# Attention: draining the weighted-value PSUM accumulator into the output staging buffers on VectorE instead of ScalarE

A Trainium2 kernel in raw Bass, reviewed for correctness before it was run.

## The reference

~~~python
import numpy as np
import jax
import jax.numpy as jnp
def _softmax(x, axis=-1):
    return jax.nn.softmax(x, axis=axis)
def _gelu(x):
    return jax.nn.gelu(x, approximate=True)
def _silu(x):
    return jax.nn.silu(x)
def _sigmoid(x):
    return jax.nn.sigmoid(x)
def _layernorm(x, axis=-1, eps=1e-05):
    m = jnp.mean(x, axis=axis, keepdims=True)
    v = jnp.var(x, axis=axis, keepdims=True)
    return (x - m) / jnp.sqrt(v + eps)
def _scatter_add(tgt, idx, src, axis=0):
    return tgt.at[idx].add(src)
def _segment_sum(src, seg, n):
    return jax.ops.segment_sum(src, seg, n)
kernel_name = 'mk_seq_postln_d1_jaxref_r4_68da40'
def setup_inputs(seed: int=0):
    np.random.seed(seed)
    _w = jnp.asarray
    def _L0_attn_setup():
        import jax, jax.numpy as jnp
        from jax import lax
        import numpy as np
        import math
        EMBED_DIM = 256
        NUM_HEADS = 16
        REDUCTION = 2
        key = jax.random.key(seed)
        ks = jax.random.split(key, 11)
        B, N, C = (2, 1024, EMBED_DIM)
        s = 1.0 / math.sqrt(C)
        return {'x': jax.random.normal(ks[0], (B, N, C), jnp.float32), 'q_w': jax.random.normal(ks[1], (C, C), jnp.float32) * s, 'q_b': jax.random.normal(ks[2], (C,), jnp.float32) * s, 'k_w': jax.random.normal(ks[3], (C, C), jnp.float32) * s, 'k_b': jax.random.normal(ks[4], (C,), jnp.float32) * s, 'v_w': jax.random.normal(ks[5], (C, C), jnp.float32) * s, 'v_b': jax.random.normal(ks[6], (C,), jnp.float32) * s, 'conv_w': jax.random.normal(ks[7], (C, 1, 3), jnp.float32) * 0.5, 'conv_b': jax.random.normal(ks[8], (C,), jnp.float32) * 0.1, 'out_w': jax.random.normal(ks[9], (C, C), jnp.float32) * s, 'out_b': jax.random.normal(ks[10], (C,), jnp.float32) * s}
    _L0_attn_in = _L0_attn_setup()
    def _L0_ffn_setup():
        import jax, jax.numpy as jnp
        import numpy as np
        B, S, H, F, G = (8, 512, 256, 1024, 128)
        EPS = 1e-05
        def _dequant(q, scales, g):
            K, N = q.shape
            w = (q.astype(jnp.float32) - 128.0).reshape(K // g, g, N) * scales[:, None, :]
            return w.reshape(K, N)
        key = jax.random.key(seed)
        ks = jax.random.split(key, 8)
        x = jax.random.normal(ks[0], (B, S, H), dtype=jnp.float32)
        ln_gamma = jnp.ones((H,), jnp.float32)
        ln_beta = jnp.zeros((H,), jnp.float32)
        fc1_q = jax.random.randint(ks[1], (H, F), 0, 64, dtype=jnp.int32)
        fc2_q = jax.random.randint(ks[2], (F, H), 0, 64, dtype=jnp.int32)
        fc1_scales = jax.random.uniform(ks[3], (H // G, F), jnp.float32) * 0.02 + 0.001
        fc2_scales = jax.random.uniform(ks[4], (F // G, H), jnp.float32) * 0.02 + 0.001
        fc1_bias = jax.random.normal(ks[5], (F,), jnp.float32) * 0.02
        fc2_bias = jax.random.normal(ks[6], (H,), jnp.float32) * 0.02
        return {'x': x, 'ln_gamma': ln_gamma, 'ln_beta': ln_beta, 'fc1_q': fc1_q, 'fc1_scales': fc1_scales, 'fc1_bias': fc1_bias, 'fc2_q': fc2_q, 'fc2_scales': fc2_scales, 'fc2_bias': fc2_bias}
    _L0_ffn_in = _L0_ffn_setup()
    _d = {'L0_attn_x': _L0_attn_in['x'], 'L0_attn_q_w': _L0_attn_in['q_w'], 'L0_attn_q_b': _L0_attn_in['q_b'], 'L0_attn_k_w': _L0_attn_in['k_w'], 'L0_attn_k_b': _L0_attn_in['k_b'], 'L0_attn_v_w': _L0_attn_in['v_w'], 'L0_attn_v_b': _L0_attn_in['v_b'], 'L0_attn_conv_w': _L0_attn_in['conv_w'], 'L0_attn_conv_b': _L0_attn_in['conv_b'], 'L0_attn_out_w': _L0_attn_in['out_w'], 'L0_attn_out_b': _L0_attn_in['out_b'], 'L0_ffn_ln_gamma': _L0_ffn_in['ln_gamma'], 'L0_ffn_ln_beta': _L0_ffn_in['ln_beta'], 'L0_ffn_fc1_q': _L0_ffn_in['fc1_q'], 'L0_ffn_fc1_scales': _L0_ffn_in['fc1_scales'], 'L0_ffn_fc1_bias': _L0_ffn_in['fc1_bias'], 'L0_ffn_fc2_q': _L0_ffn_in['fc2_q'], 'L0_ffn_fc2_scales': _L0_ffn_in['fc2_scales'], 'L0_ffn_fc2_bias': _L0_ffn_in['fc2_bias']}
    _x0 = _d['L0_attn_x']
    _d['L0_attn_x'] = jax.random.normal(jax.random.fold_in(jax.random.key(seed), 1), (8, 2048, 256), dtype=_x0.dtype)
    del _x0
    return _d
def reference(L0_attn_x, L0_attn_q_w, L0_attn_q_b, L0_attn_k_w, L0_attn_k_b, L0_attn_v_w, L0_attn_v_b, L0_attn_conv_w, L0_attn_conv_b, L0_attn_out_w, L0_attn_out_b, L0_ffn_ln_gamma, L0_ffn_ln_beta, L0_ffn_fc1_q, L0_ffn_fc1_scales, L0_ffn_fc1_bias, L0_ffn_fc2_q, L0_ffn_fc2_scales, L0_ffn_fc2_bias):
    def _L0_attn_ref(x, q_w, q_b, k_w, k_b, v_w, v_b, conv_w, conv_b, out_w, out_b):
        import jax, jax.numpy as jnp
        from jax import lax
        import numpy as np
        import math
        EMBED_DIM = 256
        NUM_HEADS = 16
        REDUCTION = 2
        B, N, C = x.shape
        H = NUM_HEADS
        D = C // H
        scale = 1.0 / math.sqrt(D)
        q = x @ q_w.T + q_b
        xd = jnp.transpose(x, (0, 2, 1))
        xd = lax.conv_general_dilated(xd, conv_w, window_strides=(REDUCTION,), padding=[(1, 1)], feature_group_count=C, dimension_numbers=('NCH', 'OIH', 'NCH'))
        xd = xd + conv_b[None, :, None]
        xd = jnp.transpose(xd, (0, 2, 1))
        k = xd @ k_w.T + k_b
        v = xd @ v_w.T + v_b
        Nk = k.shape[1]
        q = q.reshape(B, N, H, D).transpose(0, 2, 1, 3)
        k = k.reshape(B, Nk, H, D).transpose(0, 2, 1, 3)
        v = v.reshape(B, Nk, H, D).transpose(0, 2, 1, 3)
        att = jnp.einsum('bhnd,bhmd->bhnm', q, k) * scale
        att = jax.nn.softmax(att, axis=-1)
        out = jnp.einsum('bhnm,bhmd->bhnd', att, v)
        out = out.transpose(0, 2, 1, 3).reshape(B, N, C)
        return out @ out_w.T + out_b
    def _L0_ffn_ref(x, ln_gamma, ln_beta, fc1_q, fc1_scales, fc1_bias, fc2_q, fc2_scales, fc2_bias):
        import jax, jax.numpy as jnp
        import numpy as np
        B, S, H, F, G = (8, 512, 256, 1024, 128)
        EPS = 1e-05
        def _dequant(q, scales, g):
            K, N = q.shape
            w = (q.astype(jnp.float32) - 128.0).reshape(K // g, g, N) * scales[:, None, :]
            return w.reshape(K, N)
        residual = x
        mu = jnp.mean(x, axis=-1, keepdims=True)
        var = jnp.mean(jnp.square(x - mu), axis=-1, keepdims=True)
        h = (x - mu) * jax.lax.rsqrt(var + EPS) * ln_gamma + ln_beta
        hf = h.reshape(-1, H)
        w1 = _dequant(fc1_q, fc1_scales, G)
        y = hf @ w1 + fc1_bias
        y = jax.nn.silu(y)
        w2 = _dequant(fc2_q, fc2_scales, G)
        z = y @ w2 + fc2_bias
        return residual + 0.5 * z.reshape(residual.shape)
    x = L0_attn_x
    x = _layernorm(x + _L0_attn_ref(x, L0_attn_q_w, L0_attn_q_b, L0_attn_k_w, L0_attn_k_b, L0_attn_v_w, L0_attn_v_b, L0_attn_conv_w, L0_attn_conv_b, L0_attn_out_w, L0_attn_out_b), axis=-1)
    x = _layernorm(x + _L0_ffn_ref(x, L0_ffn_ln_gamma, L0_ffn_ln_beta, L0_ffn_fc1_q, L0_ffn_fc1_scales, L0_ffn_fc1_bias, L0_ffn_fc2_q, L0_ffn_fc2_scales, L0_ffn_fc2_bias), axis=-1)
    return x
_drawn_inputs = setup_inputs
def setup_inputs(seed=0):
    import zlib
    import numpy as np
    out = dict(_drawn_inputs(seed))
    spreads = {'L0_ffn_ln_gamma': (1.0, 0.2), 'L0_ffn_ln_beta': (0.0, 0.1)}
    factors = {'L0_attn_q_b': 26.569,
     'L0_attn_k_b': 200.0,
     'L0_attn_v_b': 3.293,
     'L0_attn_conv_b': 2.745,
     'L0_attn_out_b': 2.714,
     'L0_ffn_fc1_bias': 63.989,
     'L0_ffn_fc2_bias': 200.0}
    for name, (base, spread) in spreads.items():
        noise = np.random.default_rng([zlib.crc32(name.encode()), seed]).standard_normal(out[name].shape)
        drawn = base * np.exp(spread * noise) if base else spread * noise
        out[name] = jnp.asarray(drawn.astype(out[name].dtype))
    for name, factor in factors.items():
        out[name] = (out[name] * factor).astype(out[name].dtype)
    return out
~~~

## The kernel before

This version passed the check below.

Parts that the change does not touch are left out, as marked.

~~~python
from contextlib import ExitStack
import concourse.bass as bass
from concourse import mybir
F32 = mybir.dt.float32
F32R = mybir.dt.float32r
I32 = mybir.dt.int32
ALU = mybir.AluOpType
ACT = mybir.ActivationFunctionType
AX = mybir.AxisListType
P = 128
B, N, C = 8, 2048, 256
H, D = 16, 16
NK = N // 2
F = 1024
QB = 512
NB = B * N // QB
BPB = N // QB
CC = C // P
FC = F // P
TT = QB // P
KB = QB // 2
KT = NK // P
G = 4
HG = H // G
KROWS = 3 * D
HALF = P // 2
VC = 2 * D
DEN = NB * H // P
STEPS = G * KT
LEAD = 14
EARLY = 5
EPS = 1e-5
QB_C, KB_C, VB_C, CB_C, GA_C, BE_C, CW_C, B1_C = 0, 2, 4, 6, 8, 10, 12, 18
NCOLS = B1_C + FC
OB_R, B2_R, S1_R, S2_R = 0, C, 2 * C, 2 * C + CC * F
NROWS = S2_R + FC * C
def build_layer(nc, x, x_c, wq_t, wk_t, wv_t, wo_t, w1_q, w2_q, cols, rows, out):
    x_blk = x.rearrange("(n t p) c -> n p t c", t=TT, p=P)
    out_blk = out.rearrange("(n t p) c -> n p t c", t=TT, p=P)
    scratch = lambda name, shape: nc.dram_tensor(name, shape, F32, kind="Internal").ap()
    q_hi_d, q_lo_d = scratch("q_hi_d", [NB, C, QB]), scratch("q_lo_d", [NB, C, QB])
    k_hi_d, k_lo_d = scratch("k_hi_d", [B, C, NK]), scratch("k_lo_d", [B, C, NK])
    v_d = scratch("v_d", [B, P, G, KT * HG * D])
    x_cols = x_c.rearrange("b (c p) n -> b p c n", p=P)
    o_d = scratch("o_d", [NB, H, VC, QB])
# ... lines 46 to 48 left out
    with ExitStack() as whole:
        keep = lambda name, shape, dt=F32: whole.enter_context(nc.sbuf_tensor(name, shape, dt))
# ... lines 51 to 60 left out
        with ExitStack() as until_finish:
            room = lambda name, shape, dt=F32: until_finish.enter_context(nc.sbuf_tensor(name, shape, dt, side="right"))
            q_s = [room(f"q_s{g}", [P, 2, QB], F32R) for g in range(G)]
            k_s = [room(f"k_s{g}", [P, 2, NK], F32R) for g in range(G)]
            v_s = [room(f"v_s{g}", [P, KT, HG, VC]) for g in range(G)]
            q_loaded = [until_finish.enter_context(nc.semaphore(f"q_loaded{g}")) for g in range(G)]
            kv_loaded = [until_finish.enter_context(nc.semaphore(f"kv_loaded{g}")) for g in range(G)]
            w_int, w_s = room("w_int", [P, CC, F], I32), room("w_s", [P, CC, F])
            w1_f = room("w1_f", [P, CC, F])
            first_ps = [until_finish.enter_context(nc.psum_tensor(f"first_ps{i}", [P, 2, NK // 2], F32)) for i in range(2)]
            half_max = [room(f"half_max{i}", [P, 2, 2 * TT, 2]) for i in range(2)]
            first_mm, first_used = (until_finish.enter_context(nc.semaphore(n)) for n in ("first_mm", "first_used"))
            w_loaded = until_finish.enter_context(nc.semaphore("w_loaded"))
            with ExitStack() as until_attention:
                wq, wk, wv = (until_attention.enter_context(nc.sbuf_tensor(n, [P, CC, C], F32, side="right")) for n in ("wq", "wk", "wv"))
                project(nc, locals())
            two = range(2)
            mark = lambda name: whole.enter_context(nc.semaphore(name))
# ... lines 79 to 92 left out
def stage(nc):
    ctx = ExitStack()
    sb = lambda name, shape, dt=F32: ctx.enter_context(nc.sbuf_tensor(name, shape, dt))
    ps = lambda name, shape: ctx.enter_context(nc.psum_tensor(name, shape, F32))
    sem = lambda name: ctx.enter_context(nc.semaphore(name))
# ... lines 98 to 133 left out
def project(nc, e):
# ... lines 135 to 140 left out
    with ctx:
# ... lines 142 to 168 left out
        ST = 5 * 16
        CU = 2 * CC
# ... lines 171 to 285 left out
        @block.scalar
        def _(act):
            def products_out(b, j):
                m, i = BPB * b + j, j % 2
                act.wait_ge(lo_up, 1 + 2 * m)
                for h in range(CC):
                    act.wait_ge(q_mm, 1 + CC * m + h + 1 + CC)
                    nc.scalar.activation(q_f[i][:, h, :], q_ps[h][:, :], ACT.Identity,
                                         bias=qb_scaled[:, h:h + 1], scale=float(D) ** -0.5).then_inc(q_up, 1)
                act.wait_ge(k_mm, m + 1)
                for h in range(CC):
                    nc.scalar.activation(k_f[i][:, h, :], k_ps[:, h, :], ACT.Identity,
                                         bias=col[:, KB_C + h:KB_C + h + 1]).then_inc(k_up, 1)
                act.wait_ge(stored[i], 1 + BPB * ST // 2 * b + ST * (j // 2))
                act.wait_ge(v_mm, 1 + m + 2)
                nc.scalar.activation(v_f[i][:, :, :, :].rearrange("p g t x -> p t g x"),
                                     v_ps[:, :, :].rearrange("p t (g x) -> p t g x", g=G), ACT.Copy).then_inc(v_up, 2)
            act.sem_inc(q_up, CC)
            act.wait_ge(qb_up, 1)
            each_block(act, products_out)
        @block.vector
        def _(dve):
# ... lines 308 to 386 left out
def attention(nc, e):
# ... lines 388 to 399 left out
    with ctx:
        two, groups = range(2), range(G)
        RING = 3
        probs = [sb(f"probs{i}", [P, HG, QB]) for i in two]
        SQ = 32
        neg_max = [sb(f"neg_max{i}", [P, SQ], F32R) for i in two]
        max_row = [sb(f"max_row{i}", [P, SQ]) for i in two]
        o_sb = [sb(f"o_sb{i}", [P, QB]) for i in two]
        dens = [sb(f"dens{k}", [P, QB]) for k in range(DEN - 1)]
        score_ps = [ps(f"score_ps{i}", [P, QB]) for i in range(RING)]
        pv_ps = ps("pv_ps", [P, QB])
        m_loaded = [sem(f"m_loaded{g}") for g in groups]
        o_stored = [sem(f"o_stored{i}") for i in two]
        maxed, blank, row_up = (sem(n) for n in ("maxed", "neg_max_blank", "row_up"))
        scored, exped, pv_done, o_up = (sem(n) for n in ("scored", "exped", "pv_done", "o_up"))
        den_loaded, rden_up, rden_stored = sem("early_den_loaded"), sem("early_rden_up"), sem("early_rden_stored")
        begun = sem("sp_begun2")
        w_up, w_used, b1_mm, b1_up = sem("w_up"), sem("w_used"), sem("b1_mm"), sem("b1_up")
        QL, KVL, ML, OS = 6 * 16, 7 * 16, 2 * (P // SQ) * 16, 16
        half_rows = range(2)
        LD = (1 + 2 * CC) * 16
        ROWS_AT = STEPS - 7
        warm = sb("warm", [P, 1])
        FIRSTS = 2 * STEPS * NB
        TURN = (2 * KT - 1 - LEAD) % KT
        SKIP = 1
        def bank(s, u):
            return score_ps[(4 * s + u) % RING]
        assert (4 * STEPS + SKIP) % RING == 0
        block = ctx.enter_context(nc.Block())
        @block.sync
        def _(sp):
            def load_max(n, g):
                sp.wait_ge(row_up, 1 + G * n + g + 1)
                sp.wait_ge(begun, 1)
                for h in half_rows:
                    at = h * HALF + KROWS
                    row = q_s[g][at:at + 1, :, :].rearrange("p a (t q) -> p (a t) q", t=TT)
                    for k in range(P // SQ):
                        square = max_row[g % 2][k * SQ + h * 2 * TT:k * SQ + (h + 1) * 2 * TT, :]
                        sp.dma_start(row[:, :, k * SQ:(k + 1) * SQ].bitcast(F32), square).then_inc(m_loaded[g], 16)
            def one_block(n, refill, next_kv):
                for g in groups:
                    if refill and next_kv is None:
                        sp.wait_ge(scored, 4 * (STEPS * n + KT * (g + 1)))
                        sp.wait_ge(begun, 1)
                        load_q(sp, e, n + 1, g)
                    elif refill:
                        sp.wait_ge(pv_done, STEPS * n + KT * (g + 1) + 2)
                        sp.wait_ge(begun, 1)
                        load_kv(sp, e, next_kv, g)
                    if not refill and g == G - 2:
                        sp.wait_ge(rden_up, 1)
                        sp.dma_start(all_rdens[0], dens[0][:, :]).then_inc(rden_stored, 16)
                        sp.wait_ge(rden_stored, 16)
                        for i in two:
                            load_rden(sp, e, i, i)
                    sp.wait_ge(o_up, 1 + G * n + g + 1)
                    sp.wait_ge(begun, 1)
                    heads = o_d[n][g * HG:(g + 1) * HG, :, :].rearrange("h c t -> (h c) t")
                    sp.dma_start(heads, o_sb[g % 2][:, :]).then_inc(o_stored[g % 2], 16)
                    if g + 2 < G:
                        load_max(n, g + 2)
                    elif refill:
                        load_max(n + 1, g + 2 - G)
                    if refill and next_kv is not None:
                        sp.wait_ge(kv_loaded[g], KVL * (next_kv + 1))
                        sp.wait_ge(begun, 1)
                        load_q(sp, e, n + 1, g)
            sp.sem_inc(begun, 1)
            for given in (*o_stored, *m_loaded, o_up, row_up, ht_mm, hlo_up, r1_up, x1b_up, hid_up):
                sp.sem_inc(given, 1)
            load_max(0, 0)
            for g in groups[2:]:
                load_kv(sp, e, 0, g)
                load_q(sp, e, 0, g)
            load_max(0, 1)
            with sp.Fori(0, B - 1) as b:
                for j in range(BPB):
                    one_block(BPB * b + j, True, b + 1 if j == BPB - 1 else None)
            for j in range(BPB - 1):
                one_block(BPB * (B - 1) + j, True, None)
            for i in two:
                sp.wait_ge(o_stored[i], 1 + OS * (DEN - 1) * P // H * G // 2)
            for k in range(DEN - 1):
                sp.dma_start(dens[k][:, :], all_dens[k]).then_inc(den_loaded, 16)
            for i in two:
                load_rows(sp, e, i, i)
            one_block(NB - 1, False, None)
            sp.wait_ge(rden_up, DEN - 1)
            for k in range(1, DEN - 1):
                sp.dma_start(all_rdens[k], dens[k][:, :]).then_inc(rden_stored, 16)
            sp.wait_ge(rden_stored, 16 * (DEN - 1))
            for i in two:
                sp.wait_ge(o_stored[i], 1 + OS * NB * G // 2)
        @block.tensor
        def _(pe):
            def first(n, part, u):
                g, r = part // KT % G, part % KT
                n1 = n + part // STEPS
                keys, h = u // 2, u % 2
                if r == 0 and u == 0:
                    pe.wait_ge(q_loaded[g], QL * (n1 + 1))
                    if isinstance(n1, int) and n1 == 0:
                        pe.wait_ge(kv_loaded[g], KVL)
                t, a = r // 2, r % 2
                if h == 0:
                    pe.wait_ge(first_used, 2 * (STEPS * n + part) + keys + 1)
                at = slice(h * HALF, h * HALF + KROWS)
                done = pe.matmul(first_ps[keys][:, h, :], q_s[g][at, a, t * P:(t + 1) * P],
                                 k_s[g][at, a, keys * 512:(keys + 1) * 512], start=True, stop=True)
                if h == 1:
                    done.then_inc(first_mm, 1)
            def score(n, s, u):
                n, s = (n + 1, s - STEPS) if s >= STEPS else (n, s)
                g, t, a, h = s // KT, s % KT, u // 2, u % 2
                if t == 0 and u == 0:
                    pe.wait_ge(m_loaded[g], 1 + ML * (n + 1))
                skipped = SKIP if s == 0 and u < RING - SKIP else 0
                pe.wait_ge(exped, 4 * (STEPS * n + s) + u + 1 + skipped)
                at = slice(h * HALF, h * HALF + KROWS + 1)
                pe.matmul(bank(s, u)[:, :], k_s[g][at, a, t * P:(t + 1) * P],
                          q_s[g][at, a, :], start=True, stop=True).then_inc(scored, 1)
            def weigh(n, s, part):
                g, t = s // KT, s % KT
                if part == 0:
                    if t == 0:
                        pe.wait_ge(o_up, 1 + G * n + g)
                    pe.wait_ge(exped, 4 * (STEPS * n + s + 1) + RING)
                queries = slice(part * QB // 2, (part + 1) * QB // 2)
                for h in range(HG):
                    last = pe.matmul(pv_ps[h * VC:(h + 1) * VC, queries], v_s[g][:, t, h, :], probs[s % 2][:, h, queries],
                                     start=t == 0 and part == 0, stop=t == KT - 1, skip_group_check=True)
                if part == 1:
                    last.then_inc(pv_done, 1)
            def again(s, keys):
                if s == STEPS - LEAD and keys == 0:
                    pe.wait_ge(first_used, FIRSTS + 2)
                for h in range(2):
                    at = slice(h * HALF, h * HALF + KROWS)
                    pe.matmul(first_ps[1][:, h, :], q_s[G - 1][at, 0, 0:P], k_s[G - 1][at, 0, keys * 512:(keys + 1) * 512],
                              start=True, stop=True)
            def first_rows(t):
                if t == 0:
                    pe.wait_ge(attn_up, 1)
                    pe.wait_ge(first_used, FIRSTS + 1)
                for c in range(CC):
                    last = pe.matmul(first_ps[0][:, t // 2, t % 2 * C:(t % 2 + 1) * C], num[0][:, c, t * P:(t + 1) * P],
                                     wo[:, c, :], start=c == 0, stop=c == CC - 1)
                if t % 2:
                    last.then_inc(proj_mm, 1)
            def hidden_bias():
                pe.wait_ge(w_used, 1)
                pe.wait_ge(first_used, FIRSTS + 2)
                for f in range(FC):
                    for c in range(CC):
                        last = pe.matmul(first_ps[1][:, 0, f:f + 1], w1_f[:, c, f * P:(f + 1) * P],
                                         col[:, BE_C + c:BE_C + c + 1], start=c == 0, stop=c == CC - 1)
                last.then_inc(b1_mm, 1)
            def first_hidden():
                pe.wait_ge(b1_up, 1)
                pe.wait_ge(hid_up, 1 + TT)
                for c in range(CC):
                    for t in range(TT):
                        last = pe.transpose(first_ps[1][:, c, t * P:(t + 1) * P], hid[:, t, c * P:(c + 1) * P], ident[:, :])
                    last.then_inc(ht_mm, 1)
            def one_block(n, more):
                for s in range(STEPS):
                    ahead = more or s + LEAD < STEPS
                    follow = more or s + 1 < STEPS
                    if follow:
                        score(n, s + 1, 1)
                    if ahead:
                        first(n, s + LEAD, 0)
                        first(n, s + LEAD, 1)
                    else:
                        again(s, 0)
                    if follow:
                        score(n, s + 1, 2)
                    weigh(n, s, 0)
                    if follow:
                        score(n, s + 1, 3)
                    if ahead:
                        first(n, s + LEAD, 2)
                        first(n, s + LEAD, 3)
                    else:
                        again(s, 1)
                    if more or s + 2 < STEPS:
                        score(n, s + 2, 0)
                    weigh(n, s, 1)
                    if not more and ROWS_AT <= s < ROWS_AT + TT:
                        first_rows(s - ROWS_AT)
            pe.sem_inc(exped, RING)
            for part in range(EARLY, LEAD):
                for u in range(4):
                    first(0, part, u)
            for k in range(HG + 1):
                score(0, k // HG, k % HG)
            for n in range(NB):
                one_block(n, n < NB - 1)
            hidden_bias()
            first_hidden()
        @block.scalar
        def _(act):
            def exps(n, s):
                n, s = (n + 1, 0) if s == STEPS else (n, s)
                k = STEPS * n + s
                act.wait_ge(pv_done, k + 1)
                for u in range(HG):
                    act.wait_ge(scored, 4 * k + u + 1)
                    nc.scalar.activation(probs[s % 2][:, u, :], bank(s, u)[:, :], ACT.Exp).then_inc(exped, 1)
            def one_block(n, more):
                for s in range(STEPS):
                    if more or s + 1 < STEPS:
                        exps(n, s + 1)
                    if s % KT == KT - 1:
                        g = s // KT
                        act.wait_ge(o_stored[g % 2], 1 + OS * 2 * n + OS * (g // 2))
                        act.wait_ge(pv_done, STEPS * n + s + 1 + 2)
                        nc.scalar.activation(o_sb[g % 2][:, :], pv_ps[:, :], ACT.Copy).then_inc(o_up, 1)
            act.sem_inc(pv_done, 2)
            exps(0, 0)
            with act.Fori(0, NB - 1) as n:
                one_block(n, True)
            one_block(NB - 1, False)
            act.wait_ge(shifted[1], 1)
            for t in range(TT):
                nc.scalar.activation(hid[:, t, :], x1[:, t, :], ACT.Identity, bias=shift[1][:, t:t + 1],
                                     scale=rstd[1][:, t:t + 1]).then_inc(hid_up, 1)
            for c in range(CC):
                act.wait_ge(ht_mm, 1 + c + 1)
                nc.scalar.activation(h_hi[:, c, :], first_ps[1][:, c, :], ACT.Copy).then_inc(hhi_up, 1)
            nc.scalar.activation(warm[:, :], ident[:, 0:1], ACT.Silu)
        @block.vector
        def _(dve):
            def maxima(n, part):
                g, r = part // KT % G, part % KT
                t, a = r // 2, r % 2
                for keys in half_rows:
                    dve.wait_ge(first_mm, 2 * (STEPS * n + part) + keys + 1)
                    dve.reduce_max(half_max[g % 2][:, :, a * TT + t, keys], first_ps[keys][:, :, :], AX.X)\
                        .then_inc(first_used, 1)
                if r == KT - 1:
                    dve.wait_ge(first_used, 2 * (STEPS * n + part + 1) + 2)
                    halves = half_max[g % 2][:, :, :, :].rearrange("p h c k -> p (h c) k")
                    dve.tensor_reduce(neg_max[g % 2][:, 0:TT * HG], halves, AX.X, ALU.max, negate=True)\
                        .then_inc(maxed, 1)
            def rows(n, s):
                g = (s - TURN) // KT + 1
                n, g = (n + 1, 0) if g == G else (n, g)
                slot, full = (g - 2, n + 1) if g >= 2 else (g + 2, n)
                dve.wait_ge(m_loaded[slot], 1 + ML * full)
                dve.wait_ge(maxed, G * n + g + 1)
                dve.transpose(max_row[g % 2][:, :], neg_max[g % 2][:, :].bitcast(F32)).then_inc(row_up, 1)
            def first_statistics(k, src):
                for t in range(TT):
                    dve.bn_stats(stats[k][:, t, :], src[:, t, :]).then_inc(st[k], 1)
                dve.drain()
                for t in range(TT):
                    dve.bn_aggr(mv[k][:, t, :], stats[k][:, t, :]).then_inc(st[k], 1)
                dve.wait_ge(st[k], 2 * TT)
                dve.tensor_scalar(var_e[k][:, :], mv[k][:, :, 1], EPS, None, ALU.add).then_inc(st[k], 1)
            def one_block(n, more):
                for s in range(STEPS):
                    if more or s + LEAD < STEPS:
                        maxima(n, s + LEAD)
                    if s % KT == TURN and (more or s + KT < STEPS):
                        rows(n, s)
            for i in two:
                dve.memset(neg_max[i][:, :].bitcast(F32), 0.0).then_inc(blank, 1)
            dve.wait_ge(blank, 2)
            for part in range(EARLY, LEAD):
                maxima(0, part)
                if part - LEAD == TURN - KT:
                    rows(0, part - LEAD)
            with dve.Fori(0, NB - 1) as n:
                one_block(n, True)
            one_block(NB - 1, False)
            dve.wait_ge(den_loaded, 16 * (DEN - 1))
            for k in range(DEN - 1):
                dve.reciprocal(dens[k][:, :], dens[k][:, :]).then_inc(rden_up, 1)
            dve.wait_ge(xob_up, 1)
            for a in two:
                dve.wait_ge(proj_mm, a + 1)
                dve.tensor_tensor(r1[:, 2 * a:2 * a + 2, :], first_ps[0][:, a, :].rearrange("p (t c) -> p t c", c=C),
                                  x_res[0][:, 2 * a:2 * a + 2, :], ALU.add).then_inc(r1_up, 1)
            dve.wait_ge(r1_up, 1 + 2)
            first_statistics(0, r1)
            dve.wait_ge(pw[0], 1)
            for t in range(TT):
                dve.tensor_scalar(x1[:, t, :], r1[:, t, :], mv[0][:, t, 0:1], rstd[0][:, t:t + 1],
                                  ALU.subtract, ALU.mult).then_inc(x1_up, 1)
            dve.wait_ge(x1_up, TT)
            first_statistics(1, x1)
            dve.wait_ge(pw[1], 1)
            dve.scalar_tensor_tensor(out=shift[1][:, :], in0=mv[1][:, :, 0], scalar=-1.0, in1=rstd[1][:, :],
                                     op0=ALU.mult, op1=ALU.mult).then_inc(shifted[1], 1)
            dve.wait_ge(b1_mm, 1)
            dve.tensor_tensor(b1[:, :], first_ps[1][:, 0, 0:FC], col[:, B1_C:B1_C + FC], ALU.add).then_inc(b1_up, 1)
            for c in range(CC):
                dve.wait_ge(hhi_up, c + 1)
                dve.tensor_tensor(h_lo[:, c, :], first_ps[1][:, c, :], h_hi[:, c, :].bitcast(F32), ALU.subtract)\
                    .then_inc(hlo_up, 1)
        @block.gpsimd
        def _(pool):
            pool.wait_ge(scored, 4 * STEPS)
            load_w1(pool, e)
            pool.wait_ge(w_loaded, 3 * 16)
            for c in range(CC):
                pool.tensor_scalar(w1_f[:, c, :], w_int[:, c, :], -128.0, 1.0, ALU.add, ALU.mult).then_inc(w_up, 1)
            for c in range(CC):
                pool.wait_ge(w_up, c + 1)
                pool.tensor_tensor(w1_f[:, c, :], w1_f[:, c, :], w_s[:, c, :], ALU.mult).then_inc(w_up, 1)
            for c in range(CC):
                pool.wait_ge(w_up, CC + c + 1)
                pool.tensor_tensor(w_s[:, c, :], w1_f[:, c, :], col[:, GA_C + c:GA_C + c + 1].to_broadcast([P, F]),
                                   ALU.mult).then_inc(w_up, 1)
            for c in range(CC):
                pool.wait_ge(w_up, 2 * CC + c + 1)
                pool.tensor_copy(w1_hi[:, c, :], w_s[:, c, :]).then_inc(w_up, 1)
            for c in range(CC):
                pool.wait_ge(w_up, 3 * CC + c + 1)
                pool.tensor_tensor(w1_lo[:, c, :], w_s[:, c, :], w1_hi[:, c, :].bitcast(F32), ALU.subtract).then_inc(w_up, 1)
            pool.wait_ge(w_up, 5 * CC)
            pool.sem_inc(w_used, 1)
            FH = FC // CC
            load_w2(pool, e)
            pool.wait_ge(w_loaded, 2 * 3 * 16)
            for c in range(CC):
                pool.tensor_scalar(w_int[:, c, :].bitcast(F32), w_int[:, c, :], -128.0, 0.5, ALU.add, ALU.mult)\
                    .then_inc(w_up, 1)
            for c in range(CC):
                pool.wait_ge(w_up, 5 * CC + c + 1)
                pool.tensor_tensor(w_s[:, c, :], w_int[:, c, :].bitcast(F32), w_s[:, c, :], ALU.mult).then_inc(w_up, 1)
            for c in range(CC):
                pool.wait_ge(w_up, 6 * CC + c + 1)
                pool.tensor_copy(w2_hi[:, c * FH:(c + 1) * FH, :].rearrange("p a n -> p (a n)"), w_s[:, c, :])\
                    .then_inc(w_up, 1)
            for c in range(CC):
                pool.wait_ge(w_up, 7 * CC + c + 1)
                half = slice(c * FH, (c + 1) * FH)
                pool.tensor_tensor(w2_lo[:, half, :].rearrange("p a n -> p (a n)"), w_s[:, c, :],
                                   w2_hi[:, half, :].rearrange("p a n -> p (a n)").bitcast(F32), ALU.subtract).then_inc(w_up, 1)
            for j in two:
                pool.wait_ge(in_loaded[j], LD)
                pool.tensor_tensor(num[j][:, :, :], num[j][:, :, :], rden[j][:, :, :], ALU.mult).then_inc(attn_up, 1)
                pool.tensor_tensor(x_res[j][:, :, :], x_res[j][:, :, :], ob[:, :, :], ALU.add).then_inc(xob_up, 1)
            for k in two:
                pool.wait_ge(st[k], 2 * TT + 1)
                pool.tensor_tensor(rstd[k][:, :], var_e[k][:, :], minus_half[:, :], ALU.pow).then_inc(pw[k], 1)
            pool.wait_ge(x1_up, TT)
            pool.tensor_tensor(e["x1_b2_0"][:, :, :], x1[:, :, :], b2_half[:, :, :], ALU.add).then_inc(x1b_up, 1)
def finish(nc, e):
    x_blk, out_blk, o_d, rden_d, all_dens, all_rdens, ident, wo = (
        e[k] for k in ("x_blk", "out_blk", "o_d", "rden_d", "all_dens", "all_rdens", "ident", "wo"))
    w1_hi, w1_lo, w2_hi, w2_lo, b1, ob, b2_half, minus_half = (
        e[k] for k in ("w1_hi", "w1_lo", "w2_hi", "w2_lo", "b1", "ob", "b2_half", "minus_half"))
    x_in, num, rden, r1, x1, hid, h_hi, h_lo, shift, stats, mv, var_e, rstd = (
        e[k] for k in ("x_res", "num", "rden", "r1", "x1", "hid", "h_hi", "h_lo", "shift", "stats", "mv", "var_e", "rstd"))
    in_loaded, st, pw, shifted, attn_up, xob_up, proj_mm, r1_up, x1_up, x1b_up, hid_up, ht_mm, hhi_up, hlo_up = (
        e[k] for k in ("in_loaded", "st", "pw", "shifted", "attn_up", "xob_up", "proj_mm", "r1_up", "x1_up", "x1b_up",
                       "hid_up", "ht_mm", "hhi_up", "hlo_up"))
    ctx, sb, ps, sem = stage(nc)
    with ctx:
        two = range(2)
        RING = FC
        UNROLL = 4
        r3 = sb("r3", [P, TT, C])
        x1_b2 = [e["x1_b2_0"]] + [sb(f"x1_b2_{i}", [P, TT, C]) for i in range(1, UNROLL)]
        act_f = [sb(f"act_f{i}", [P, QB]) for i in range(RING)]
        a_hi = [sb(f"a_hi{i}", [P, FC, QB], F32R) for i in two]
        a_lo = [sb(f"a_lo{i}", [P, FC, QB], F32R) for i in two]
        y_out = [sb(f"y_out{i}", [P, TT, C]) for i in two]
        dens = sb("last_dens", [P, QB])
        proj_ps = [ps(f"proj_ps{i}", [P, 2, C]) for i in two]
        ht_ps = [ps(f"ht_ps{c}", [P, QB]) for c in range(CC)]
        fc1_ps = [ps(f"fc1_ps{i}", [P, QB]) for i in two]
        fc2_ps = [ps(f"fc2_ps{i}", [P, 2, C]) for i in two]
        den_loaded, rden_stored = sem("den_loaded"), sem("rden_stored")
        out_stored = [sem(f"out_stored{i}") for i in two]
        rden_up = sem("rden_up")
        fc1_mm, act_up, ahi_up, alo_up, fc2_mm, r3_up, y_up = (
            sem(n) for n in ("fc1_mm", "act_up", "ahi_up", "alo_up", "fc2_mm", "r3_up", "y_up"))
        sp_begun = sem("sp_begun3")
        LD = (1 + 2 * CC) * 16
        SN = 2 * TT + 1
        LAST = NB + 1
        TURNS = (NB - 4) // UNROLL
        block = ctx.enter_context(nc.Block())
        class Round:
            def __init__(self, i, k):
                self.i, self.k, self.n = i, k, UNROLL * i + 2 + k
            def has(self, d):
                return not isinstance(self.i, int) or 0 <= self.n + d < NB
            def buf(self, d, count=2):
                return (2 + self.k + d) % count
            def pair(self, d):
                return 2 * self.i + (2 + self.k + d) // 2
        def rounds(eng, body, behind_two=lambda: None):
            for n in range(2):
                body(Round(0, n - 2))
            behind_two()
            with eng.Fori(0, TURNS) as i:
                for k in range(UNROLL):
                    body(Round(i, k))
            for n in range(2 + UNROLL * TURNS, LAST + 1):
                body(Round(TURNS, n - 2 - UNROLL * TURNS))
        @block.sync
        def _(sp):
            def body(r):
                n = r.n
                if r.has(0) and r.has(2):
                    sp.wait_ge(r1_up, 2 * n + 3)
                    sp.wait_ge(sp_begun, 1)
                    load_rows(sp, e, n + 2, r.buf(2))
                    load_rden(sp, e, n + 2, r.buf(2))
                if r.has(-2):
                    sp.wait_ge(y_up, 1 + TT * n - TT)
                    sp.wait_ge(sp_begun, 1)
                    sp.dma_start(out_blk[n - 2], y_out[r.buf(-2)][:, :, :]).then_inc(out_stored[r.buf(-2)], 16)
            sp.sem_inc(sp_begun, 1)
            for given in out_stored:
                sp.sem_inc(given, 1)
            sp.dma_start(dens[:, :], all_dens[DEN - 1]).then_inc(den_loaded, 16)
            def last_rden():
                sp.wait_ge(rden_up, 1)
                sp.dma_start(all_rdens[DEN - 1], dens[:, :]).then_inc(rden_stored, 16)
                sp.wait_ge(rden_stored, 16)
            rounds(sp, body, last_rden)
            for j in two:
                sp.wait_ge(out_stored[j], 1 + 16 * NB // 2)
        @block.tensor
        def _(pe):
            def project_out(n, j):
                pe.wait_ge(attn_up, n + 1)
                pe.wait_ge(r1_up, 1 + 2 * n)
                for t in range(TT):
                    for c in range(CC):
                        last = pe.matmul(proj_ps[t // 2][:, t % 2, :], num[j][:, c, t * P:(t + 1) * P], wo[:, c, :],
                                         start=c == 0, stop=c == CC - 1)
                    if t % 2:
                        last.then_inc(proj_mm, 1)
            def turn_hidden(n):
                pe.wait_ge(hid_up, 1 + TT * n + TT)
                pe.wait_ge(hlo_up, 1 + CC * n)
                for c in range(CC):
                    for t in range(TT):
                        last = pe.transpose(ht_ps[c][:, t * P:(t + 1) * P], hid[:, t, c * P:(c + 1) * P], ident[:, :])
                    last.then_inc(ht_mm, 1)
            def fc1(n, f):
                if f == 0:
                    pe.wait_ge(hlo_up, 1 + CC * n + CC)
                pe.wait_ge(act_up, FC * n + f + 1)
                cut = slice(f * P, (f + 1) * P)
                pairs = [(w, h, c) for c in range(CC) for w, h in ((w1_hi, h_hi), (w1_lo, h_hi), (w1_hi, h_lo))]
                for i, (w, h, c) in enumerate(pairs):
                    last = pe.matmul(fc1_ps[f % 2][:, :], w[:, c, cut], h[:, c, :], start=i == 0,
                                     stop=i == len(pairs) - 1)
                last.then_inc(fc1_mm, 1)
# ... lines 859 to 885 left out
        @block.scalar
        def _(act):
            def hidden_hi(n):
                act.wait_ge(fc1_mm, 1 + FC * n)
                for c in range(CC):
                    act.wait_ge(ht_mm, 1 + CC * n + c + 1)
                    nc.scalar.activation(h_hi[:, c, :], ht_ps[c][:, :], ACT.Copy).then_inc(hhi_up, 1)
            def silu(n, f):
                act.wait_ge(alo_up, FC * n + f + 1)
                act.wait_ge(fc1_mm, 1 + FC * n + f + 1)
                nc.scalar.activation(act_f[f % RING][:, :], fc1_ps[f % 2][:, :], ACT.Silu,
                                     bias=b1[:, f:f + 1]).then_inc(act_up, 1)
            def normalise(n, k, src, dst, up):
                act.wait_ge(shifted[k], n + 1)
                for t in range(TT):
                    nc.scalar.activation(dst[:, t, :], src[:, t, :], ACT.Identity, bias=shift[k][:, t:t + 1],
                                         scale=rstd[k][:, t:t + 1]).then_inc(up, 1)
            def body(r):
                n = r.n
                for f in range(FC):
                    if r.has(0):
                        silu(n, f)
                    if f == 2 and r.has(-2):
                        act.wait_ge(out_stored[r.buf(-2)], 1 + 16 * r.pair(-2))
                        normalise(n - 2, 2, r3, y_out[r.buf(-2)], y_up)
                    if f == 4 and r.has(1):
                        act.wait_ge(ht_mm, 1 + CC * n + CC)
                        normalise(n + 1, 1, x1, hid, hid_up)
                if r.has(1):
                    hidden_hi(n + 1)
            act.sem_inc(act_up, 2)
            act.sem_inc(y_up, 1)
            rounds(act, body)
        @block.vector
        def _(dve):
# ... lines 921 to 1036 left out
def kernel(L0_attn_x, L0_attn_q_w, L0_attn_q_b, L0_attn_k_w, L0_attn_k_b, L0_attn_v_w, L0_attn_v_b, L0_attn_conv_w,
# ... lines 1038 to 1060 left out
    args = {k: nc.dram_tensor(k + "_in", v.shape, mybir.dt.from_np(v.dtype), kind="ExternalInput").ap()
            for k, v in arrays.items()}
    out = nc.dram_tensor("y_out_d", (B * N, C), F32, kind="ExternalOutput").ap()
# ... lines 1064 to 1067 left out
~~~

## The change

ScalarE carries every exponential of the attention phase, so the change takes the four copies of `pv_ps` per query block off it. VectorE, which already runs the row maxima, now drains the accumulator into `o_sb` at the end of each head group. The waits on `o_stored` and `pv_done` and the increment of `o_up` keep their values, so the consumers on SyncE and TensorE stay as they are.

~~~diff
--- before.py
+++ after.py
@@ -611,13 +611,8 @@
             def one_block(n, more):
                 for s in range(STEPS):
                     if more or s + 1 < STEPS:
                         exps(n, s + 1)
-                    if s % KT == KT - 1:
-                        g = s // KT
-                        act.wait_ge(o_stored[g % 2], 1 + OS * 2 * n + OS * (g // 2))
-                        act.wait_ge(pv_done, STEPS * n + s + 1 + 2)
-                        nc.scalar.activation(o_sb[g % 2][:, :], pv_ps[:, :], ACT.Copy).then_inc(o_up, 1)
             act.sem_inc(pv_done, 2)
             exps(0, 0)
             with act.Fori(0, NB - 1) as n:
                 one_block(n, True)
@@ -664,8 +659,13 @@
                     if more or s + LEAD < STEPS:
                         maxima(n, s + LEAD)
                     if s % KT == TURN and (more or s + KT < STEPS):
                         rows(n, s)
+                    if s % KT == KT - 1:
+                        g = s // KT
+                        dve.wait_ge(o_stored[g % 2], 1 + OS * 2 * n + OS * (g // 2))
+                        dve.wait_ge(pv_done, STEPS * n + s + 1 + 2)
+                        dve.tensor_copy(o_sb[g % 2][:, :], pv_ps[:, :]).then_inc(o_up, 1)
             for i in two:
                 dve.memset(neg_max[i][:, :].bitcast(F32), 0.0).then_inc(blank, 1)
             dve.wait_ge(blank, 2)
             for part in range(EARLY, LEAD):
~~~

## The check

The check is the build for the chip, then a run in the instruction-level simulator with its race detector on. The run must end, and the outputs must be finite and agree with the reference within bounds. The ways it can end:

A. it passes
B. a data race: two accesses to the same memory (SBUF, PSUM or DRAM) that nothing orders, a PSUM bank conflict among them
C. a semaphore race: a wait that different increments can meet, or an increment or clear that is not ordered with a wait and can change what the wait sees
D. deadlock or hang: instructions wait on each other for ever, whether the build finds the cycle, the simulator stops, or the run times out
E. NaN or inf turns up in an output or on the way
F. wrong values: finite, but they differ from the reference by more than the check allows
G. a read of memory that was never written or still holds another tile's data, or an access out of bounds
H. the build refuses the kernel: no space, an operand or instruction that the hardware rules do not allow, or a check of the builder such as low-precision accumulation
I. the chip stops the program with an error

## The review, before the run

Constants: STEPS = 32, KT = 8, G = 4, LEAD = 14, TURN = 1, NB = 32, ROWS_AT = 25.

**`pv_ps`.** TensorE writes it and VectorE now reads it. The read follows `dve.wait_ge(pv_done, STEPS * n + s + 1 + 2)`. With the 2 that ScalarE adds, that value means `weigh(n, s, 1)` has completed. The next group's first write waits on `o_up, 1 + G * n + g`. The Trainium skill's PSUM page makes simultaneous access to one bank an error, and these two waits exclude it. Safe.

**`o_sb`.** VectorE writes after `o_stored[g % 2]` covers the store of group g−2. SyncE reads after `o_up`. The counts match the old ones. Safe.

**Semaphore bases.** SyncE adds 1 to `o_stored` and `o_up`, and ScalarE adds 2 to `pv_done` before any exponential. TensorE's `pv_done` increments depend on `exped`, so they come later. Safe.

**ScalarE without the copy.** `exps` still waits for `pv_done` at k + 1 before it overwrites `probs`. Safe.

**Dtype and shape.** This is an fp32 [128, 512] copy from PSUM to SBUF, one PSUM input on VectorE. Legal, with the same values as before.

**Steady-state progress.** At s % 8 == 7, VectorE stops until `weigh(n, s, 1)` is done.
- Before that weigh, TensorE needs `first(n, s + 14)`, which needs the maxima of part s + 13. VectorE has already issued those.
- TensorE also needs `exped`, which ScalarE supplies without VectorE's copy.
- `m_loaded` for group g+1 is needed at step 8g+6. It comes from `rows` at step 8g+1, also earlier in VectorE's order.
- SyncE's `load_max(n, g + 2)` waits for `rows` at step 8g+9, after the copy at 8g+7. Its consumer is at step 8g+14.

The loop over the first 31 blocks therefore advances.

**Last block (least trust).** Here VectorE's position matters for something else. Its last maxima are at s = 17, and `s + KT < STEPS` leaves the last `rows` at s = 17. In the old version VectorE then left `one_block(NB - 1, False)` and ran `dve.reciprocal(dens[k]...).then_inc(rden_up, 1)` while TensorE was still in steps 18 to 31. That early reciprocal is needed inside the block:
- SyncE at g == G − 2 executes `sp.wait_ge(rden_up, 1)`, then stores `all_rdens[0]` and calls `load_rden`.
- GpSimd waits `in_loaded[j], LD`, with LD = (1 + 2·2)·16 = 80. `load_rows` alone cannot supply this, because the reciprocal loads are part of it. Only then does GpSimd raise `attn_up`.
- TensorE at s = 25 runs `first_rows(0)`, which begins `pe.wait_ge(attn_up, 1)`. Nothing presets `attn_up`.

After the change VectorE must also do the copies at s = 23 and s = 31 before it leaves `one_block`. The copy at 23 passes, because TensorE gets beyond step 23 and `o_stored[0]` covers group 0. The copy at 31 waits for `pv_done` ≥ 32·31 + 31 + 3 = 1026.

TensorE stops in `first_rows(0)` after `weigh(31, 25, 1)`, when `pv_done` is 2 + 992 + 26 = 1020. The remaining six weighs stand behind `first_rows(0)` in TensorE's program order.

The cycle is:
1. VectorE's copy at s = 31 waits for TensorE's `pv_done`.
2. TensorE waits for `attn_up` from GpSimd.
3. GpSimd waits for `in_loaded` from SyncE's `load_rden`.
4. SyncE waits for `rden_up`.
5. `rden_up` comes from VectorE's reciprocal, which is behind the copy at s = 31.

No other instruction raises `rden_up` (the attention phase's own `early_rden_up`) or `attn_up` in this phase. ScalarE cannot help either: it waits on `scored`. The old version avoided the cycle because ScalarE held the last copy and VectorE was free after s = 17.

Every access up to that point is ordered, so no race or bad value should be reported earlier.

Chances: A 3%, B 2%, C 2%, D 90%, E 0.5%, F 1%, G 0.5%, H 0.5%, I 0.5%.

Forecast: D

## The result

The version deadlocked.

~~~text
DeadlockException: Deadlock detected!
simulate(): machine quiescent with 19 timeline(s) still parked — deadlock:
  core 0 I-2184: parked on SemWait { wait: SyncWait { sync_type: semaphore, id: 172, ant_name: Some("early_rden_up"), wait_mode: sem_ge_imm, wait_value: Some(1), wait_reg: None }, receive_overhead_ns: 0 }
  core 0 I-26055: parked on SemWait { wait: SyncWait { sync_type: semaphore, id: 148, ant_name: Some("attn_up"), wait_mode: sem_ge_imm, wait_value: Some(1), wait_reg: None }, receive_overhead_ns: 12 }
  core 0 I-27145: parked on SemWait { wait: SyncWait { sync_type: semaphore, id: 167, ant_name: Some("scored"), wait_mode: sem_ge_imm, wait_value: Some(4078), wait_reg: None }, receive_overhead_ns: 8 }
  core 0 I-27147: parked on DeviceAcquire { device: Engine { engine: Activation, component: WAIT_STAGE }, role: OTHER, parts: DeviceParts { mask: 65535, mode: 0 } }
  core 0 I-27149: parked on DeviceAcquire { device: Engine { engine: Activation, component: WAIT_STAGE }, role: OTHER, parts: DeviceParts { mask: 65535, mode: 0 } }
  core 0 I-27151: parked on DeviceAcquire { device: Engine { engine: Activation, component: WAIT_STAGE }, role: OTHER, parts: DeviceParts { mask: 65535, mode: 0 } }
  core 0 I-27791: parked on SemWait { wait: SyncWait { sync_type: semaphore, id: 169, ant_name: Some("pv_done"), wait_mode: sem_ge_imm, wait_value: Some(1026), wait_reg: None }, receive_overhead_ns: 7 }
  core 0 I-27793: parked on DeviceAcquire { device: Engine { engine: DVE, component: WAIT_STAGE }, role: OTHER, parts: DeviceParts { mask: 65535, mode: 0 } }
  core 0 I-27794: parked on DeviceAcquire { device: Engine { engine: DVE, component: WAIT_STAGE }, role: OTHER, parts: DeviceParts { mask: 65535, mode: 0 } }
  core 0 I-27795: parked on DeviceAcquire { device: Engine { engine: DVE, component: WAIT_STAGE }, role: OTHER, parts: DeviceParts { mask: 65535, mode: 0 } }
  core 0 I-27797: parked on DeviceAcquire { device: Engine { engine: DVE, component: WAIT_STAGE }, role: OTHER, parts: DeviceParts { mask: 65535, mode: 0 } }
  core 0 I-27884: parked on SemWait { wait: SyncWait { sync_type: semaphore, id: 137, ant_name: Some("in_loaded0"), wait_mode: sem_ge_imm, wait_value: Some(80), wait_reg: None }, receive_overhead_ns: 35 }
  core 0 I-27885: parked on DeviceAcquire { device: Engine { engine: Pool, component: WAIT_STAGE }, role: OTHER, parts: DeviceParts { mask: 65535, mode: 0 } }
  core 0 I-27887: parked on DeviceAcquire { device: Engine { engine: Pool, component: WAIT_STAGE }, role: OTHER, parts: DeviceParts { mask: 65535, mode: 0 } }
[cut]
~~~

## The repair

A later version passed the same check. Against the failing version:

~~~diff
--- before.py
+++ after.py
@@ -640,50 +640,52 @@
                     dve.tensor_reduce(neg_max[g % 2][:, 0:TT * HG], halves, AX.X, ALU.max, negate=True)\
                         .then_inc(maxed, 1)
             def rows(n, s):
                 g = (s - TURN) // KT + 1
                 n, g = (n + 1, 0) if g == G else (n, g)
                 slot, full = (g - 2, n + 1) if g >= 2 else (g + 2, n)
                 dve.wait_ge(m_loaded[slot], 1 + ML * full)
                 dve.wait_ge(maxed, G * n + g + 1)
                 dve.transpose(max_row[g % 2][:, :], neg_max[g % 2][:, :].bitcast(F32)).then_inc(row_up, 1)
+            def sums(n, g):
+                dve.wait_ge(o_stored[g % 2], 1 + OS * 2 * n + OS * (g // 2))
+                dve.wait_ge(pv_done, STEPS * n + KT * (g + 1) + 2)
+                dve.tensor_copy(o_sb[g % 2][:, :], pv_ps[:, :]).then_inc(o_up, 1)
             def first_statistics(k, src):
                 for t in range(TT):
                     dve.bn_stats(stats[k][:, t, :], src[:, t, :]).then_inc(st[k], 1)
                 dve.drain()
                 for t in range(TT):
                     dve.bn_aggr(mv[k][:, t, :], stats[k][:, t, :]).then_inc(st[k], 1)
                 dve.wait_ge(st[k], 2 * TT)
                 dve.tensor_scalar(var_e[k][:, :], mv[k][:, :, 1], EPS, None, ALU.add).then_inc(st[k], 1)
             def one_block(n, more):
                 for s in range(STEPS):
                     if more or s + LEAD < STEPS:
                         maxima(n, s + LEAD)
                     if s % KT == TURN and (more or s + KT < STEPS):
                         rows(n, s)
-                    if s % KT == KT - 1:
-                        g = s // KT
-                        dve.wait_ge(o_stored[g % 2], 1 + OS * 2 * n + OS * (g // 2))
-                        dve.wait_ge(pv_done, STEPS * n + s + 1 + 2)
-                        dve.tensor_copy(o_sb[g % 2][:, :], pv_ps[:, :]).then_inc(o_up, 1)
+                    if s % KT == KT - 1 and (more or s < STEPS - 1):
+                        sums(n, s // KT)
             for i in two:
                 dve.memset(neg_max[i][:, :].bitcast(F32), 0.0).then_inc(blank, 1)
             dve.wait_ge(blank, 2)
             for part in range(EARLY, LEAD):
                 maxima(0, part)
                 if part - LEAD == TURN - KT:
                     rows(0, part - LEAD)
             with dve.Fori(0, NB - 1) as n:
                 one_block(n, True)
             one_block(NB - 1, False)
             dve.wait_ge(den_loaded, 16 * (DEN - 1))
             for k in range(DEN - 1):
                 dve.reciprocal(dens[k][:, :], dens[k][:, :]).then_inc(rden_up, 1)
+            sums(NB - 1, G - 1)
             dve.wait_ge(xob_up, 1)
             for a in two:
                 dve.wait_ge(proj_mm, a + 1)
                 dve.tensor_tensor(r1[:, 2 * a:2 * a + 2, :], first_ps[0][:, a, :].rearrange("p (t c) -> p t c", c=C),
                                   x_res[0][:, 2 * a:2 * a + 2, :], ALU.add).then_inc(r1_up, 1)
             dve.wait_ge(r1_up, 1 + 2)
             first_statistics(0, r1)
             dve.wait_ge(pw[0], 1)
             for t in range(TT):
~~~

## Which parts matter

Each of these was run through the same check:

- only the part of the repair at lines 649 to 649 (from `def first_statistics(k, src):`) of the failing version: deadlocked, as before
- the repair without its part at lines 663 to 667 (from `if s % KT == KT - 1:`) of the failing version: deadlocked, as before
- the repair without its part at lines 681 to 681 (from `dve.wait_ge(xob_up, 1)`) of the failing version: deadlocked, as before

## Why

**The fault.** VectorE runs its program in order, and the change puts a wait for the end of the attention phase in front of work that the phase needs before it can end. The moved lines run in every block, the last one included:

`dve.wait_ge(pv_done, STEPS * n + s + 1 + 2)`

With n = 31 and s = 31 this asks for 992 + 34 = 1026. In VectorE's code that wait is inside `one_block(NB - 1, False)`. The line `dve.reciprocal(dens[k][:, :], dens[k][:, :]).then_inc(rden_up, 1)` comes after it.

**Code order on each engine, in the last block:**
- TensorE issues `weigh(31, 25, 1)`, then `first_rows(0)` with `pe.wait_ge(attn_up, 1)`, then the weighs of steps 26 to 31. At the wait, `pv_done` stands at 2 + 992 + 26 = 1020. The six missing increments lie behind the wait.
- GpSimd has `pool.wait_ge(in_loaded[j], LD)`, with LD = 80, ahead of the multiply that raises `attn_up`.
- SyncE at g = 2 has `sp.wait_ge(rden_up, 1)` ahead of `load_rden`.
- VectorE has the wait for 1026 ahead of the reciprocals that raise `rden_up`.

So VectorE waits for TensorE, TensorE for GpSimd, GpSimd for SyncE and SyncE for VectorE.

The report shows all four: `early_rden_up` at 1, `attn_up` at 1, `in_loaded0` at 80 and `pv_done` at 1026. The ScalarE entry also fits. Before `first_rows(0)` TensorE has issued `score(31, 27, 0)`, so `scored` is 4·1019 + 1 = 4077. ScalarE is parked on 4078, a victim outside the cycle.

In the old code the last copy sat on ScalarE. VectorE's last work in the block was at s = 17, so it reached the reciprocals while TensorE was still in the block.

**The repair.** Two edits do the work.
- The guard `if s % KT == KT - 1 and (more or s < STEPS - 1):` takes the copy at s = 31 of the last block out of `one_block`. VectorE's last wait in the block is then for 992 + 23 + 3 = 1018, which TensorE passes before `first_rows(0)`. The reciprocals run, `rden_up` rises, and the chain opens.
- `sums(NB - 1, G - 1)` after the reciprocals puts that copy back. Its threshold is 992 + 32 + 2 = 1026, the same as before.

The definition of `sums` only gathers the three lines, with the same thresholds. Added alone it still deadlocked.

Without the guard the run deadlocked, as the cycle predicts. Without the late call it also deadlocked. That run's report is not printed, but the code gives a different cause. `o_up` would end at 1 + 127 = 128, while SyncE asks for 1 + 124 + 3 + 1 = 129 before the last store.

This is a cure. The wait on the accumulator stays, and only its place in VectorE's program moves.

**Not settled.** The report is cut after 14 of 19 timelines. The bodies of `load_rows` and `load_rden` are left out, so their split of the 80 counts is read from `LD` and the parked wait. Whether `sums` could stand later, or whether keeping only the last copy on ScalarE would do, was not run.

## On a chip

It would hang on a chip too: the cycle lies in the program order of the engines and in semaphore counts, and no timing can open it. This rests on the code and on the Trainium skill's page "Debugging Trainium Hangs", which lists unsatisfiable semaphore waits as a cause of hangs; no chip run is shown.

## The review in hindsight

The review was right, and the cycle it listed is the one the report shows, down to the value 1026. The deciding step was to treat the last block separately and ask what VectorE used to do after s = 17: "In the old version VectorE then left `one_block(NB - 1, False)` and ran `dve.reciprocal(dens[k]...).then_inc(rden_up, 1)` while TensorE was still in steps 18 to 31."

It then counted `pv_done` at the point where TensorE stops, 1020 against 1026, and followed `rden_up` through SyncE and GpSimd back to `attn_up`. The steady-state check was sound as well: the waits printed in the report all belong to the last block or to work around it.

One step rested on an inference. That `load_rows` cannot by itself reach 80 was taken from `LD`, since the helper's body is left out; the parked `in_loaded0` wait agrees with it.

## What to carry to other kernels

When a wait moves to another engine, list everything that comes after it in that engine's program, and ask whether whoever satisfies the wait needs any of it first. Unchanged thresholds and increments do not keep a schedule live; here every count was the same as before.

Check the peeled last trip apart from the steady loop, because epilogue work overlapped into it can depend on the engine being free early. When an instruction is taken out of a loop to break a cycle, the instruction, with any increment that others wait for, must still be issued somewhere: the run without the late copy deadlocked too.
